# A change to a kernel

A Trainium2 kernel in Tile for eight cores. Each change is traced through the code before it is run; then its result is given, and at the end why.

## The inputs

The reference program's inputs, by name, type and shape, before any split over the cores:

~~~text
L0_attn_a_x: bfloat16 [2, 2048, 256]
L0_attn_a_w_qkv: bfloat16 [256, 768]
L0_attn_a_w_out: bfloat16 [256, 256]
L0_attn_a_pos_bias: bfloat16 [44, 16]
L0_attn_a_scale_embed: bfloat16 [44, 16]
L0_attn_a_if_gain: bfloat16 [16]
L0_attn_b_Wqkv: bfloat16 [256, 768]
L0_attn_b_Wo: bfloat16 [256, 256]
L0_ffn_W1: bfloat16 [8, 1024, 256]
L0_ffn_b1: bfloat16 [8, 1024]
L0_ffn_W2: bfloat16 [8, 256, 1024]
L0_ffn_b2: bfloat16 [8, 256]
~~~

## The kernel

This version passes the check below.

~~~python
import numpy as np
import ml_dtypes
import concourse.bass as bass
from concourse import mybir
BF = mybir.dt.bfloat16
F32 = mybir.dt.float32
AF = mybir.ActivationFunctionType
ALU = mybir.AluOpType
GROUP = [list(range(8))]
DIAG = [128, 96, 384]
EPS = 1e-5
LO, HI = 1e-26, 1e26
def input_shard_spec():
    w = ("core_a", "core_b", "hbm")
    return {
        "L0_ffn_W1": (w, None, None),
        "L0_ffn_b1": (w, None),
        "L0_ffn_W2": (w, None, None),
        "L0_ffn_b2": (w, None),
    }
def _consts():
    p = np.arange(128)
    c = {}
    c["ident"] = np.eye(128)
    e = np.arange(16)
    c["hmask"] = np.concatenate([p[:, None] // 16 + 8 * ct == e[None, :] for ct in range(2)], 1).astype(float)
    c["pmask"] = ((p[:, None] // 16) % 2 == np.arange(2)[None, :]).astype(float)
    gs = np.zeros((128, 128))
    gm = np.zeros((128, 2))
    for h in range(16):
        gs[h, p // 16 == h % 8] = 1.0
        gm[h, h // 8] = 1.0
    c["gsel"] = gs
    c["gmask"] = gm
    return c
BANKS = [[0, 1, 2], [3, 4, 10], [5, 6, 7], [8, 9]]
def _rope():
    inv = 1.0 / 10000.0 ** (np.arange(0, 16, 2, dtype=np.float32) / 16)
    fr = np.outer(np.arange(2048, dtype=np.float32), inv)
    emb = np.concatenate([fr, fr], -1)
    e = np.arange(128) % 16
    tab = np.stack([np.cos(emb).T[e], np.sin(emb).T[e]], 1)
    return tab.reshape(128, 2, 4, 512).transpose(2, 0, 1, 3)
def kernel(tc, ins, outs):
    nc = tc.nc
    bf = ml_dtypes.bfloat16
    cdict = _consts()
    offs, n = {}, 0
    for k, v in cdict.items():
        offs[k] = (n, n + v.shape[1])
        n += v.shape[1]
    cb_dram = nc.inline_tensor(np.concatenate(list(cdict.values()), 1).astype(bf), name="cbf")
    rope_dram = nc.inline_tensor(_rope().astype(bf), name="crope")
    indc = np.zeros((11, 4, 3))
    for b, gs in enumerate(BANKS):
        for u, g in enumerate(gs):
            indc[g, b, u] = 1.0
    ind_dram = nc.inline_tensor(indc.astype(bf), name="cind")
    fl = np.ones((8, 128, 2), np.float32)
    for r in (0, 4):
        fl[r, :, 0] = 0.0
        fl[r, :96, 1] = 0.0
    flag_dram = nc.inline_tensor(fl, name="cflag")
    deltas = list(range(41)) + DIAG
    tt = np.arange(512).reshape(4, 128).T
    neg_dram = nc.inline_tensor(np.where(tt[:, :, None] < np.array(deltas), -1e30, 0.0).astype(np.float32), name="cneg")
    x_d = ins["L0_attn_a_x"].rearrange("b t c -> (b t) c")
    out_d = outs[0].rearrange("b t c -> (b t) c")
    pid = nc.sync.partition_id()
    pidv = nc.vector.partition_id()
    with tc.sbuf_pool(name="per", bufs=1) as per, tc.sbuf_pool(name="wk", bufs=2) as wk, \
            tc.psum_pool(name="psm", bufs=1) as psm, \
            tc.tile_pool(name="dr", bufs=1, space=bass.MemoryType.DRAM) as dr:
        cnt = [0]
        state = {"mm": [6, 7, 0, 1], "i": 0}
        def bank(b, shape, dt=F32):
            cnt[0] += 1
            return psm.tile(shape, dt, name=f"ps{cnt[0]}", offset=2048 * b)
        def mm(shape, dt=F32):
            l = state["mm"]
            state["i"] += 1
            return bank(l[state["i"] % len(l)], shape, dt)
        def AP(t, dims):
            return bass.AP(tensor=t.tensor, offset=t.offset, ap=[list(t.ap[0])] + dims)
        xb = per.tile([128, 7, 256], BF, name="xb")
        hs = nc.s_assert_within((pid * 512 + 3712) & 4095, 0, 3712,
                                skip_runtime_bounds_check_because="a multiple of 512 plus 128, modulo 4096, is at most 3712")
        nc.sync.dma_start(out=xb[:, 0:3, :], in_=x_d[bass.ds(hs, 384), :].rearrange("(n p) c -> p n c", p=128))
        x_own = x_d[bass.ds(pid * 512, 512), :].rearrange("(n p) c -> p n c", p=128)
        nc.sync.dma_start(out=xb[:, 3:4, :], in_=x_own[:, 0:1, :])
        nc.sync.dma_start(out=xb[:, 4:7, :], in_=x_own[:, 1:4, :])
        flg = per.tile([128, 2], F32, name="flg")
        nc.sync.dma_start(out=flg[:], in_=flag_dram[bass.ds(pid, 1), :, :].rearrange("o p c -> (o p) c"))
        cb = per.tile([128, n], BF, name="cb")
        nc.scalar.dma_start(out=cb[:], in_=cb_dram[:, :])
        wa = per.tile([128, 2, 768], BF, name="wa")
        nc.scalar.dma_start(out=wa[:], in_=ins["L0_attn_a_w_qkv"].rearrange("(k p) n -> p k n", p=128))
        sem_in = per.tile([44, 16], BF, name="sem_in")
        nc.scalar.dma_start(out=sem_in[:], in_=ins["L0_attn_a_scale_embed"][:, :])
        warm = per.tile([1, 1], F32, name="warm")
        nc.vector.memset(warm[:], 0.0)
        nc.scalar.activation(warm[:], warm[:], AF.Exp)
        pbx = per.tile([11, 4, 32], BF, name="pbx")
        nc.vector.memset(pbx[:], 0.0)
        pb_d = ins["L0_attn_a_pos_bias"]
        for par in range(2):
            nc.sync.dma_start(out=pbx[5 * par:5 * par + 5, :, 0:16], in_=pb_d[0:40, :].rearrange("(g j u) h -> u g j h", g=5, u=2)[par])
        nc.sync.dma_start(out=pbx[10:11, :, 0:16], in_=pb_d[40:44, :].rearrange("(o j) h -> o j h", o=1))
        ind = per.tile([11, 4, 3], BF, name="ind")
        nc.sync.dma_start(out=ind[:], in_=ind_dram[:, :, :])
        gain = per.tile([16, 1], BF, name="gain")
        nc.sync.dma_start(out=gain[:], in_=ins["L0_attn_a_if_gain"].rearrange("(a b) -> a b", b=1))
        z = wk.tile([128, 2688], BF, name="Ph", bufs=3)
        nc.gpsimd.memset(z[:], 0.0)
        Dm = [dr.tile([128, 2688], BF, name=f"Dm{i}") for i in range(4)]
        Dh = dr.tile([40, 1280], BF, name="Dh")
        nc.sync.dma_start(out=Dh[:, :], in_=z[0:40, 0:1280])
        nc.sync.dma_start(out=Dm[0][:, :], in_=z[:])
        w12 = wk.tile([128, 2, 2048], BF, name="every")
        w1 = w12[:, 0, :].rearrange("p (a b) -> p a b", a=8)
        w2 = w12[:, 1, :].rearrange("p (a b) -> p a b", a=2)
        nc.sync.dma_start(out=w1, in_=ins["L0_ffn_W1"].rearrange("g (k p) n -> p (g k) n", p=128))
        nc.sync.dma_start(out=w2, in_=ins["L0_ffn_W2"].rearrange("g (k p) n -> p (g k) n", p=128))
        wo_raw = per.tile([128, 2, 256], BF, name="wo_raw")
        nc.sync.dma_start(out=wo_raw[:], in_=ins["L0_attn_a_w_out"].rearrange("(k p) n -> p k n", p=128))
        b1n = per.tile([8, 128], BF, name="b1n")
        nc.sync.dma_start(out=b1n[:], in_=ins["L0_ffn_b1"].rearrange("g (k p) -> (g k) p", p=128))
        b2 = per.tile([1, 256], BF, name="b2")
        nc.sync.dma_start(out=b2[:], in_=ins["L0_ffn_b2"][:, :])
        wbq = per.tile([128, 2, 768], BF, name="wbq")
        nc.sync.dma_start(out=wbq[:], in_=ins["L0_attn_b_Wqkv"].rearrange("(k p) n -> p k n", p=128))
        tabs = per.tile([128, 2, 512], BF, name="tabs")
        nc.sync.dma_start(out=tabs[:], in_=rope_dram[bass.ds(pid & 3, 1), :, :, :].rearrange("o p s t -> (o p) s t"))
        wob = per.tile([128, 2, 256], BF, name="wob")
        nc.sync.dma_start(out=wob[:], in_=ins["L0_attn_b_Wo"].rearrange("(k p) n -> p k n", p=128))
        for i in range(1, 4):
            nc.sync.dma_start(out=Dm[i][:, :], in_=z[:])
        def C(k):
            return cb[:, offs[k][0]:offs[k][1]]
        ident = C("ident")
        nhalf = per.tile([128, 8], F32, name="nhalf")
        nc.vector.memset(nhalf[:], -0.5)
        ones1 = per.tile([1, 168], BF, name="ones1")
        nc.vector.memset(ones1[:], 1.0)
        zrow = per.tile([1, 272], BF, name="zrow")
        nc.vector.memset(zrow[:], 0.0)
        onec = per.tile([128, 1], BF, name="onec")
        nc.vector.memset(onec[:], 1.0)
        kT = per.tile([128, 2, 896], BF, name="kT")
        qe = per.tile([128, 2, 600], BF, name="qe")
        qo = per.tile([128, 2, 600], BF, name="qo")
        for t_ in (qe, qo):
            nc.vector.memset(t_[:, :, 0:40], 0.0)
            nc.vector.memset(t_[:, :, 548:600], 0.0)
        VB = [per.tile([128, 4, 16, 17], BF, name=f"VB{c}") for c in range(4)]
        V = per.tile([128, 12, 16, 17], BF, name="V")
        nc.gpsimd.memset(V[:, :, :, 16:17], 1.0)
        for c in range(4):
            nc.gpsimd.memset(VB[c][:, :, :, 16:17], 1.0)
        pmf = per.tile([128, 2], F32, name="pmf")
        nc.gpsimd.tensor_copy(pmf[:], C("pmask"))
        recs = per.tile([128, 8, 16], F32, name="recs")
        okt = per.tile([128, 8, 16], BF, name="okt")
        x1 = per.tile([128, 4, 256], F32, name="x1")
        x2 = per.tile([128, 4, 256], F32, name="x2")
        M = per.tile([128, 2, 256], BF, name="M")
        bM = per.tile([1, 256], BF, name="bM")
        woa = per.tile([128, 2, 256], BF, name="woa")
        def ln_stats(xs, nb, nm):
            st = wk.tile([128, nb, 6], F32, name="st" + nm)
            mv = wk.tile([128, nb, 2], F32, name="mv" + nm)
            for b in range(nb):
                nc.vector.bn_stats(st[:, b, :], xs(b))
            for b in range(nb):
                nc.vector.bn_aggr(mv[:, b, :], st[:, b, :])
            ve = wk.tile([128, nb], F32, name="ve" + nm)
            nc.vector.tensor_scalar(ve[:], mv[:, :, 1], EPS, None, op0=ALU.add)
            return mv, ve
        def rstd(ve, nb, nm):
            rs = wk.tile([128, nb], F32, name="rs" + nm)
            nc.gpsimd.tensor_tensor(rs[:], ve[:], nhalf[:, 0:nb], op=ALU.pow)
            return rs
        def copy(act, dst, src):
            (nc.scalar.copy if act else nc.vector.tensor_copy)(dst, src)
        xT = per.tile([128, 2, 896], BF, name="xT")
        lnA = {}
        def stats_a(bl, nm):
            mv, ve = ln_stats(lambda b: xb[:, bl[b], :], len(bl), nm)
            rs = rstd(ve, len(bl), nm)
            for i, b in enumerate(bl):
                lnA[b] = (mv[:, i, 0:1], rs[:, i:i + 1])
        def norm_a(bl):
            tps = []
            for b, act in bl:
                xn = wk.tile([128, 256], BF, name="xna", bufs=4)
                nc.vector.tensor_scalar(xn[:], xb[:, b, :], *lnA[b], op0=ALU.subtract, op1=ALU.mult)
                tp = mm([128, 2, 128], BF)
                for k in range(2):
                    nc.tensor.transpose(tp[:, k, :], xn[:, 128 * k:128 * k + 128], ident)
                if act:
                    nc.scalar.copy(xT[:, :, 128 * b:128 * b + 128], tp[:])
                else:
                    tps.append((b, tp))
            for b, tp in tps:
                nc.vector.tensor_copy(xT[:, :, 128 * b:128 * b + 128], tp[:])
        def qproj(ct, a, b):
            ps = mm([128, 512])
            for k in range(2):
                nc.tensor.matmul(ps[:, 0:b - a], lhsT=wa[:, k, 128 * ct:128 * ct + 128], rhs=xT[:, k, 384 + a:384 + b], start=(k == 0), stop=(k == 1))
            copy(a > 0, qe[:, ct, 40 + a:40 + b], ps[:, 0:b - a])
            return lambda: nc.scalar.copy(qo[:, ct, 39 + a:39 + b], ps[:, 0:b - a])
        def kproj(ct, a, b, parts):
            ps = mm([128, 512])
            for k in range(2):
                nc.tensor.matmul(ps[:, 0:b - a], lhsT=wa[:, k, 256 + 128 * ct:384 + 128 * ct], rhs=xT[:, k, a:b], start=(k == 0), stop=(k == 1))
            return [lambda u=u, v=v: nc.scalar.copy(kT[:, ct, u:v], ps[:, u - a:v - a]) for (u, v) in parts]
        def vproj(b):
            a, nt = (128 * b, 128) if b < 7 else ((384 - 96 + 128 * (b - 7), 128) if b < 11 else (344, 40))
            ps = mm([128, 256])
            for k in range(2):
                nc.tensor.matmul(ps[0:nt, :], lhsT=xT[:, k, a:a + nt], rhs=wa[:, k, 512:768], start=(k == 0), stop=(k == 1))
            src = ps[0:nt, :].rearrange("p (h d) -> p h d", d=16)
            if b in (0, 1, 2, 7, 11):
                f = 1 if b == 7 else 0
                nc.scalar.activation(V[0:nt, b, :, 0:16], src, AF.Copy, scale=flg[0:nt, f:f + 1])
            else:
                nc.scalar.copy(V[0:nt, b, :, 0:16], src)
        wse = per.tile([128, 2, 44, 16], BF, name="wse")
        def prep_wse():
            sprep = per.tile([44, 8, 16], BF, name="sprep")
            nc.gpsimd.tensor_copy(sprep[:], AP(sem_in[:], [[0, 8], [1, 16]]))
            seps = mm([128, 64])
            nc.tensor.matmul(seps[:, 0:44], lhsT=sprep[:].rearrange("p a b -> p (a b)"), rhs=ident[0:44, 0:44], start=True, stop=True)
            sew = per.tile([128, 44], F32, name="sew")
            def scale():
                nc.vector.tensor_scalar(sew[:], seps[:, 0:44], 1.0, 0.25, op0=ALU.add, op1=ALU.mult)
            def rest():
                for ct in range(2):
                    nc.gpsimd.tensor_tensor(wse[:, ct], AP(C("hmask")[:, 16 * ct:16 * ct + 16], [[0, 44], [1, 16]]), AP(sew[:], [[1, 44], [0, 16]]), op=ALU.mult)
                for b in (0, 1, 2, 7, 11):
                    f = 1 if b == 7 else 0
                    nc.gpsimd.tensor_scalar(V[:, b, :, 16], V[:, b, :, 16], flg[:, f:f + 1], None, op0=ALU.mult)
            return scale, rest
        def prep_ffn():
            w2T = wk.tile([128, 8, 256], BF, name="w2T", bufs=1)
            for o8 in range(8):
                tp = mm([128, 2, 128], BF)
                for k in range(2):
                    nc.tensor.transpose(tp[:, k, :], w2[:, k, 128 * o8:128 * o8 + 128], ident)
                nc.scalar.copy(w2T[:, o8, :].rearrange("p (a b) -> p a b", a=2), tp[:])
            b1p = mm([128, 8], BF)
            nc.tensor.transpose(b1p[:], b1n[:], ident[0:8, 0:8])
            b1T = per.tile([128, 8], BF, name="b1T")
            nc.scalar.copy(b1T[:], b1p[:])
            yield
            for k in range(2):
                ps = mm([128, 256])
                for o8 in range(8):
                    nc.tensor.matmul(ps[:], lhsT=w1[:, o8, 128 * k:128 * k + 128], rhs=w2T[:, o8, :], start=(o8 == 0), stop=(o8 == 7))
                nc.scalar.copy(M[:, k, :], ps[:])
                yield
            ps = mm([1, 256])
            for o8 in range(8):
                nc.tensor.matmul(ps[:], lhsT=b1T[:, o8:o8 + 1], rhs=w2T[:, o8, :], start=(o8 == 0), stop=False)
                if o8 == 3:
                    yield
            nc.tensor.matmul(ps[:], lhsT=ident[0:1, 0:1], rhs=b2[:], start=False, stop=True)
            nc.scalar.copy(bM[:], ps[:])
        def prep_woa():
            gps = mm([128, 2])
            nc.tensor.matmul(gps[:], lhsT=C("gsel")[0:16, :], rhs=grhs[:], start=True, stop=True)
            gv = per.tile([128, 2], F32, name="gv")
            nc.scalar.copy(gv[:], gps[:])
            for k in range(2):
                nc.scalar.activation(woa[:, k, :], wo_raw[:, k, :], AF.Copy, scale=gv[:, k:k + 1])
        bMb = per.tile([128, 256], F32, name="bMb")
        def prep_bmb():
            ps = mm([128, 256])
            nc.tensor.matmul(ps[:], lhsT=ones1[:, 0:128], rhs=bM[:], start=True, stop=True)
            nc.scalar.copy(bMb[:], ps[:])
        wrot = per.tile([128, 2, 2, 16, 16], BF, name="wrot")
        grhs = per.tile([16, 2], BF, name="grhs")
        def prep_gain():
            gf = per.tile([16, 1], F32, name="gf")
            nc.gpsimd.tensor_copy(gf[:], gain[:])
            nc.gpsimd.tensor_scalar(grhs[:], C("gmask")[0:16, :], gf[:, 0:1], None, op0=ALU.mult)
        def prep_wrot():
            for k in range(2):
                src = wbq[:, k, 0:512].rearrange("p (w h d) -> p w h d", d=16, w=2)
                nc.gpsimd.tensor_scalar(wrot[:, k, :, :, 0:8], src[:, :, :, 8:16], -1.0, None, op0=ALU.mult)
                nc.gpsimd.tensor_copy(wrot[:, k, :, :, 8:16], src[:, :, :, 0:8])
        Phs, prods, pts = {}, {}, {}
        Phh = per.tile([40, 80, 16], BF, name="Phh")
        def products(i, ct, fine=False):
            n0 = 168 if i == 0 else 128
            s_lo = -40 if i == 0 else 128 * i
            d = n0 - 128
            prod = wk.tile([128, 44, 168], BF, name="prod", bufs=3)
            prods[i, ct] = prod
            kd = kT[:, ct, 384 + 128 * i - 128:384 + 128 * i]
            qd = qe[:, ct, 40 + 128 * i:168 + 128 * i]
            if d:
                nc.gpsimd.memset(prod[:, 41:44, 0:d], 0.0)
            nc.gpsimd.tensor_tensor(prod[:, 41:43, d:n0], AP(qd, [[0, 2], [1, 128]]), AP(kd, [[32, 2], [1, 128]]), op=ALU.mult)
            nc.gpsimd.tensor_tensor(prod[:, 43, d:n0], qd, kT[:, ct, 128 * i:128 + 128 * i], op=ALU.mult)
            for par in range(2):
                ns = 21 - par
                qs = (qe, qo)[par][:, ct, s_lo + 40:s_lo + 40 + n0]
                kk = kT[:, ct, 384 + s_lo:384 + s_lo + n0]
                pieces = [(nc.vector, 0, 8), (nc.vector, 8, ns)]
                if ct == 1 and par == 1:
                    pieces = [(nc.gpsimd, 16, 20), (nc.vector, 0, 8), (nc.vector, 8, 16)]
                if fine:
                    pieces = [(e, j, min(j + 4, b_)) for (e, a_, b_) in pieces for j in range(a_, b_, 4)]
                for (eng, j0, j1) in pieces:
                    eng.tensor_tensor(prod[:, par + 2 * j0:par + 2 * j1 - 1:2, 0:n0],
                                      bass.AP(tensor=qs.tensor, offset=qs.offset + 2 * j0, ap=[list(qs.ap[0]), [2, j1 - j0], [1, n0]]),
                                      AP(kk, [[0, j1 - j0], [1, n0]]), op=ALU.mult)
                    if eng is nc.vector:
                        yield
        SLOTS = [[8 * g + 2 * j for j in range(4)] for g in range(5)] + [[8 * g + 2 * j + 1 for j in range(4)] for g in range(5)] + [[40, 41, 42, 43]]
        scs, pTs = {}, {}
        def scores(i, ct):
            n0 = 168 if i == 0 else 128
            if ct == 0:
                scs[i] = [bank(2 + b, [128, 3, 168]) for b in range(4)]
                pTs[i] = wk.tile([128, 11, 168], BF, name="pT", bufs=1)
                for b in range(4):
                    nc.tensor.matmul(scs[i][b][:].rearrange("p a b -> p (a b)"), lhsT=pbx[:].rearrange("g a b -> g (a b)"), rhs=AP(ind[:, b, :], [[1, 3], [0, 168]]), start=True, stop=False, skip_group_check=True)
            for b, gs in enumerate(BANKS):
                for u, g in enumerate(gs):
                    for j, sl in enumerate(SLOTS[g]):
                        nc.tensor.matmul(scs[i][b][32 * j:32 * j + 16, u, 0:n0], lhsT=wse[:, ct, sl, :], rhs=prods[i, ct][:, sl, 0:n0],
                                         start=False, stop=(ct == 1), skip_group_check=True, tile_position=(0, 32 * j))
                if ct == 1:
                    for u, g in enumerate(gs):
                        if u == 0 and g != gs[-1] and gs[1] == g + 1:
                            m = 3 if gs[-1] == g + 2 else 2
                            nc.scalar.activation(pTs[i][:, g:g + m, 0:n0], scs[i][b][:, 0:m, 0:n0], AF.Exp)
                        elif g == 10:
                            nc.scalar.activation(pTs[i][:, g, 0:n0], scs[i][b][:, u, 0:n0], AF.Exp)
        def scores_late(i):
            pTs[i] = wk.tile([128, 11, 168], BF, name="pT", bufs=1)
            for b, gs in enumerate(BANKS):
                sc = bank(5, [128, 3, 168])
                nc.tensor.matmul(sc[:].rearrange("p a b -> p (a b)"), lhsT=pbx[:].rearrange("g a b -> g (a b)"), rhs=AP(ind[:, b, :], [[1, 3], [0, 168]]), start=True, stop=False, skip_group_check=True)
                for ct in range(2):
                    for u, g in enumerate(gs):
                        for j, sl in enumerate(SLOTS[g]):
                            nc.tensor.matmul(sc[32 * j:32 * j + 16, u, 0:128], lhsT=wse[:, ct, sl, :], rhs=prods[i, ct][:, sl, 0:128],
                                             start=False, stop=(ct == 1), skip_group_check=True, tile_position=(0, 32 * j))
                    if ct == 0:
                        yield
                m = 2 if gs[-1] == 10 else len(gs)
                nc.scalar.activation(pTs[i][:, gs[0]:gs[0] + m, 0:128], sc[:, 0:m, 0:128], AF.Exp)
                if m < len(gs):
                    nc.scalar.activation(pTs[i][:, 10, 0:128], sc[:, m, 0:128], AF.Exp)
                yield
        def to_keys(i, bks=(0, 1), act=True):
            jobs = [("m", 40 if i == 0 else 0, 128, bks)]
            if i == 0:
                jobs.append(("h", 0, 40, (6, 7)))
            todo = []
            for (nm, lo, nt, bb) in jobs:
                pts[i, nm] = pt = wk.tile([nt, 704], BF, name="pt" + nm)
                tp = [bank(b_, [128, 8, 4, 32], BF) for b_ in bb]
                for u, gs in enumerate(([0, 1, 2, 3, 4, 10], [5, 6, 7, 8, 9])):
                    for v, g in enumerate(gs):
                        nc.tensor.transpose(tp[u][0:nt, v].rearrange("p a b -> p (a b)"), pTs[i][:, g, lo:lo + nt], ident)
                copy(act, AP(pt[:], [[128, 5], [32, 4], [1, 16]]), tp[0][0:nt, 0:5, :, 0:16])
                copy(act, AP(pt[:, 640:704], [[16, 4], [1, 16]]), tp[0][0:nt, 5, :, 0:16])
                copy(act, AP(pt[:, 16:704], [[128, 5], [32, 4], [1, 16]]), tp[1][0:nt, 0:5, :, 0:16])
                hold = Phh
                if nm == "m":
                    hold = Phs[i] = wk.tile([128, 168, 16], BF, name="Ph", bufs=3)
                todo.append((Dm[i][:, :] if nm == "m" else Dh[:, :], 2688 if nm == "m" else 1280, pt, nt, hold))
            for (dram, pitch, pt, nt, hold) in todo:
                sk = bass.AP(tensor=dram.tensor, offset=dram.offset, ap=[[pitch + 16, nt], [1, 656]])
                nc.sync.dma_start(out=sk, in_=pt[0:nt, 0:656])
            for (dram, pitch, pt, nt, hold) in todo:
                nc.sync.dma_start(out=hold[:].rearrange("p t h -> p (t h)"), in_=dram)
        xg = per.tile([128, 4, 2, 128], BF, name="xg")
        def attn_out(src, wo, xres, xdst, nm, bk, act, ok=None):
            rec = recs[:, ok] if ok is not None else wk.tile([128, 16], F32, name="rec" + nm)[:]
            nc.vector.reciprocal(rec, src[:, :, 16])
            at = wk.tile([128, 16, 16], BF, name="at" + nm)
            nc.vector.tensor_tensor(at[:], src[:, :, 0:16], AP(rec, [[1, 16], [0, 16]]), op=ALU.mult)
            yield
            tp = bank(bk, [128, 2, 128], BF)
            for k in range(2):
                nc.tensor.transpose(tp[:, k, :], at[:, 8 * k:8 * k + 8, :].rearrange("p a b -> p (a b)"), ident)
            aT = wk.tile([128, 2, 128], BF, name="aT" + nm)
            copy(act, aT[:], tp[:])
            yield
            ps = bank(bk, [128, 256])
            for k in range(2):
                nc.tensor.matmul(ps[:], lhsT=aT[:, k, :], rhs=wo[:, k, :], start=(k == 0), stop=(k == 1))
            nc.vector.tensor_tensor(xdst, ps[:], xres, op=ALU.add)
        def ffn_blk(x, dst, nm, bk, act):
            mv, ve = ln_stats(lambda b: x, 1, nm)
            xc = wk.tile([128, 256], BF, name="xc" + nm)
            nc.vector.tensor_scalar(xc[:], x, mv[:, 0, 0:1], None, op0=ALU.subtract)
            rs = rstd(ve, 1, nm)
            yield
            x1b = wk.tile([128, 256], F32, name="xb" + nm)
            nc.gpsimd.tensor_tensor(x1b[:], x, bMb[:], op=ALU.add)
            tp = bank(bk, [128, 2, 128], BF)
            for k in range(2):
                nc.tensor.transpose(tp[:, k, :], xc[:, 128 * k:128 * k + 128], ident)
            xT_ = wk.tile([128, 2, 128], BF, name="fT" + nm)
            copy(act, xT_[:], tp[:])
            yield
            ps = bank(bk, [128, 256])
            for k in range(2):
                nc.tensor.matmul(ps[:], lhsT=xT_[:, k, :], rhs=M[:, k, :], start=(k == 0), stop=(k == 1))
            nc.vector.scalar_tensor_tensor(out=dst, in0=ps[:], scalar=rs[:, 0:1], in1=x1b[:], op0=ALU.mult, op1=ALU.add)
        QM = per.tile([128, 4, 2, 2, 128], BF, name="QM")
        KT = [per.tile([128, 4, 2, 128], BF, name=f"KT{c}") for c in range(4)]
        acc = [per.tile([128, 16, 17], F32, name=f"acc{q}") for q in range(4)]
        accd = set()
        arrived = {}
        def gather(dst, src):
            with tc.collective(replica_groups=GROUP, shared_outs=[dst[:]], sems=1) as cc:
                (recv,) = cc.sems
                cc.remote_dma_broadcast_einops(dst[:], src, remote_sem=recv, repeat="R p f -> S p R f")
                cc.wait_inc(recv, 16, acquire=[dst[:]])
        def rope_mm(c, w, bk):
            ps = bank(bk, [128, 2, 2, 128])
            for ct in range(2):
                for k in range(2):
                    o_ = 256 * w + 128 * ct
                    nc.tensor.matmul(ps[:, 0, ct, :], lhsT=wbq[:, k, o_:o_ + 128], rhs=xg[:, c, k, :], start=(k == 0), stop=(k == 1))
                for k in range(2):
                    nc.tensor.matmul(ps[:, 1, ct, :], lhsT=wrot[:, k, w, 8 * ct:8 * ct + 8, :].rearrange("p a b -> p (a b)"),
                                     rhs=xg[:, c, k, :], start=(k == 0), stop=(k == 1))
            return ps
        def rope_ew(c, ps, dst):
            m_ = wk.tile([128, 2, 2, 128], BF, name="ropem")
            for s in range(2):
                nc.vector.tensor_tensor(m_[:, s], ps[:, s], AP(tabs[:, s, 128 * c:128 * c + 128], [[0, 2], [1, 128]]), op=ALU.mult)
            nc.vector.tensor_tensor(dst, m_[:, 0], m_[:, 1], op=ALU.add)
        def chain(i):
            bk = 6 + i % 2
            Wd = wk.tile([128, 3, 16, 17], BF, name="Wd")
            for di in range(3):
                vb = {0: 2, 1: 7, 2: 0}[di] + i
                pp_ = pts[i, "m"][:, 656 + 16 * di:672 + 16 * di]
                nc.gpsimd.tensor_tensor(Wd[:, di], V[:, vb], AP(pp_, [[1, 16], [0, 17]]), op=ALU.mult)
            yield
            o = bank(bk, [128, 16, 17])
            of = o[:].rearrange("p h e -> p (h e)")
            for di in range(3):
                nc.tensor.matmul(of, lhsT=ident, rhs=Wd[:, di].rearrange("p h e -> p (h e)"), start=(di == 0), stop=False, skip_group_check=True)
            yield
            for h in range(16):
                if i == 0:
                    nc.tensor.matmul(o[0:40, h, :], lhsT=Phh[:, 40:80, h], rhs=V[0:40, 11, h, :], start=False, stop=False, skip_group_check=True)
                else:
                    nc.tensor.matmul(o[0:40, h, :], lhsT=Phs[i - 1][:, 128:168, h], rhs=V[:, 2 + i, h, :], start=False, stop=False, skip_group_check=True)
            yield
            for h in range(16):
                nc.tensor.matmul(o[:, h, :], lhsT=Phs[i][:, 0:128, h], rhs=V[:, 3 + i, h, :], start=False, stop=(h == 15), skip_group_check=True)
                if h == 7 and i >= 2:
                    yield
            yield
            yield from post(i, o, i)
        def post(i, o, ok=None):
            bk = 6 + i % 2
            act = i <= 1
            yield from attn_out(o, woa, xb[:, 3 + i, :], x1[:, i, :], "A", bk, act, ok)
            yield from ffn_blk(x1[:, i, :], x2[:, i, :], "f", bk, act)
            mv, ve = ln_stats(lambda b: x2[:, i, :], 1, "g")
            rs = rstd(ve, 1, "g")
            yield
            xn = wk.tile([128, 256], BF, name="xng")
            nc.vector.tensor_scalar(xn[:], x2[:, i, :], mv[:, 0, 0:1], rs[:, 0:1], op0=ALU.subtract, op1=ALU.mult)
            yield
            tp = bank(bk, [128, 2, 128], BF)
            for k in range(2):
                nc.tensor.transpose(tp[:, k, :], xn[:, 128 * k:128 * k + 128], ident)
            copy(act, xg[:, i], tp[:])
            yield
            kv = wk.tile([128, 512], BF, name="kv")
            every = wk.tile([128, 8, 512], BF, name="every")
            psv = bank((0, 4, bk, bk)[i], [128, 256])
            if i < 2:
                ps = rope_mm(i, 1, bk)
            for k in range(2):
                nc.tensor.matmul(psv[:], lhsT=xg[:, i, k, :], rhs=wbq[:, k, 512:768], start=(k == 0), stop=(k == 1))
            if i >= 2:
                copy(act, kv[:, 256:512], psv[:])
                yield
                ps = rope_mm(i, 1, bk)
            rope_ew(i, ps, kv[:, 0:256].rearrange("p (a b) -> p a b", a=2))
            if i < 2:
                copy(act, kv[:, 256:512], psv[:])
            arrived[i] = every
            gather(every, kv[:])
            yield
            ps = rope_mm(i, 0, 1 if i == 0 else bk)
            qr = wk.tile([128, 2, 128], BF, name="qr")
            rope_ew(i, ps, qr[:])
            for par in range(2):
                nc.vector.tensor_scalar(QM[:, i, :, par, :], qr[:], pmf[:, par:par + 1], None, op0=ALU.mult)
        base = nc.s_assert_within(pidv & 4, 0, 4, skip_runtime_bounds_check_because="only bit 2 is kept")
        def unpack(c, parts=(0, 1)):
            if 0 in parts:
                nc.vector.tensor_copy(KT[c][:].rearrange("p s a t -> p s (a t)"), arrived[c][:, bass.ds(base, 4), 0:256])
            if 1 in parts:
                nc.vector.tensor_copy(VB[c][:, :, :, 0:16], arrived[c][:, bass.ds(base, 4), 256:512].rearrange("p s (h d) -> p s h d", d=16))
        tile_no = [0]
        bg = []
        def stream(passes):
            tiles = []
            for n_, (q, ks, last) in enumerate(passes):
                tl = [(c, ct, gp, sp) for c in ks for ct in range(2) for gp in range(2) for sp in range(2)]
                ps_ = {"q": q, "bank": 4 + n_ % 2, "last": last}
                tiles += [(ps_, t, j == 0, j == len(tl) - 1) for j, t in enumerate(tl)]
            pend = []
            def flush(ps_, t, first, last, pt):
                c, ct, gp, sp = t
                q = ps_["q"]
                if first:
                    ps_["O"] = bank(ps_["bank"], [128, 16, 17])
                    nc.tensor.matmul(ps_["O"][:].rearrange("p h e -> p (h e)"), lhsT=ones1[:, 0:128], rhs=zrow[:], start=True, stop=False, skip_group_check=True)
                O = ps_["O"]
                for u in range(2):
                    for s in range(2):
                        for par in range(2):
                            h = 8 * ct + 2 * (2 * gp + u) + par
                            nc.tensor.matmul(O[:, h, :], lhsT=pt[:, u, s, par, :], rhs=VB[c][:, 2 * sp + s, h, :],
                                             start=False, stop=(last and u + s + par == 3), skip_group_check=True)
                if last:
                    if q in accd:
                        nc.vector.tensor_tensor(acc[q][:], O[:], acc[q][:], op=ALU.add)
                    elif not ps_["last"]:
                        nc.vector.tensor_copy(acc[q][:], O[:])
                        accd.add(q)
                    if ps_["last"]:
                        bg.append(tail(q, src=acc[q] if q in accd else O))
            for (ps_, t, first, last) in tiles:
                c, ct, gp, sp = t
                st = bank(2 * (tile_no[0] % 2), [128, 2, 2, 2, 128])
                tile_no[0] += 1
                for s in range(2):
                    for u in range(2):
                        p0 = 32 * (2 * gp + u)
                        nc.tensor.matmul(st[:, u, s], lhsT=KT[c][p0:p0 + 32, 2 * sp + s, ct, :],
                                         rhs=QM[p0:p0 + 32, ps_["q"], ct], start=True, stop=True)
                pt = wk.tile([128, 2, 2, 2, 128], BF, name="pb", bufs=4)
                nc.scalar.activation(pt[:], st[:], AF.Exp, scale=0.25)
                pend.append((ps_, t, first, last, pt))
                if len(pend) > 2:
                    flush(*pend.pop(0))
                yield
            while pend:
                flush(*pend.pop(0))
        def tail(q, fast=True, src=None):
            bk = 6 + q % 2
            act = q == 3
            x3 = wk.tile([128, 256], F32, name="x3")
            yield from attn_out(src or acc[q], wob, x2[:, q, :], x3[:], "B", bk, act, 4 + q if fast else None)
            w = 258 if fast and q == 3 else 256
            fin = wk.tile([128, 258], BF, name="fin")
            if w > 256:
                nc.gpsimd.memset(fin[:, 256:258], 0.0)
                cl = wk.tile([128, 8, 16], F32, name="cl", bufs=1)
                nc.vector.tensor_scalar(cl[:], recs[:], LO, HI, op0=ALU.max, op1=ALU.min)
                nc.vector.tensor_tensor(okt[:], cl[:], recs[:], op=ALU.is_equal)
                nc.vector.tensor_reduce(fin[:, 256:257], okt[:].rearrange("p a b -> p (a b)"), mybir.AxisListType.X, ALU.min)
            yield from ffn_blk(x3[:], fin[:, 0:256], "t", bk, act)
            ev = wk.tile([128, 8, w], BF, name="every")
            gather(ev, fin[:, 0:w])
            yield
            if w > 256:
                arrived["ok"] = ev
            nc.sync.dma_start(out=out_d[:, :].rearrange("(r i p) c -> i p r c", r=8, p=128)[q], in_=ev[:, :, 0:256])
        def shifted_a(i, Vd, pbrow, neg):
            sc = bank(0, [128, 2, 512])
            for b in range(2):
                nc.tensor.matmul(sc[:, b, 0:352], lhsT=ones1[:, 0:128], rhs=pbrow[:, 352 * b:352 * b + 352], start=True, stop=False, skip_group_check=True)
            for ct in range(2):
                for sl, dl in enumerate(deltas):
                    pr = wk.tile([128, 256], BF, name="xng")
                    k0 = 384 + 128 * i - dl
                    nc.vector.tensor_tensor(pr[:, 0:128], qe[:, ct, 40 + 128 * i:168 + 128 * i], kT[:, ct, k0:k0 + 128], op=ALU.mult)
                    c0 = 16 * (sl % 22)
                    nc.tensor.matmul(sc[:, sl // 22, c0:c0 + 16], lhsT=pr[:, 0:128], rhs=wse[:, ct, sl, :], start=False, stop=(ct == 1), skip_group_check=True)
            ss = wk.tile([128, 44, 16], F32, name="prod", bufs=3)
            for b in range(2):
                nc.vector.tensor_tensor(ss[:, 22 * b:22 * b + 22], sc[:, b, 0:352].rearrange("p (s h) -> p s h", h=16),
                                        AP(neg[:, i, 22 * b:22 * b + 22], [[1, 22], [0, 16]]), op=ALU.add)
            mx = wk.tile([128, 16], F32, name="recA")
            nc.vector.tensor_reduce(mx[:], ss[:].rearrange("p s h -> p h s"), mybir.AxisListType.X, ALU.max)
            nc.vector.tensor_tensor(ss[:], ss[:], AP(mx[:], [[0, 44], [1, 16]]), op=ALU.subtract)
            nc.scalar.activation(ss[:], ss[:], AF.Exp)
            o = wk.tile([128, 16, 17], F32, name="every")
            for sl, dl in enumerate(deltas):
                vs = wk.tile([128, 16, 17], BF, name="pb", bufs=4)
                r0 = 384 + 128 * i - dl
                nc.sync.dma_start(out=vs[:].rearrange("p h e -> p (h e)"), in_=Vd[r0:r0 + 128, :])
                pv = o if sl == 0 else wk.tile([128, 16, 17], F32, name="Wd")
                nc.vector.tensor_tensor(pv[:], vs[:], AP(ss[:, sl, :], [[1, 16], [0, 17]]), op=ALU.mult)
                if sl:
                    nc.vector.tensor_tensor(o[:], o[:], pv[:], op=ALU.add)
            return o
        def shifted_b(q):
            O = bank(4, [128, 16, 17])
            nc.tensor.matmul(O[:].rearrange("p h e -> p (h e)"), lhsT=ones1[:, 0:128], rhs=zrow[:], start=True, stop=False, skip_group_check=True)
            for h in range(16):
                ct, p0, par = h // 8, 32 * ((h % 8) // 2), h % 2
                S = bank(0, [128, 4, 512])
                for c in range(4):
                    nc.tensor.matmul(S[:, c].rearrange("p (s t) -> p s t", s=4), lhsT=QM[p0:p0 + 32, q, ct, par, :], rhs=KT[c][p0:p0 + 32, :, ct, :], start=True, stop=True)
                mx = wk.tile([128, 1], F32, name="mxB")
                nc.vector.tensor_reduce(mx[:], S[:].rearrange("p c t -> p (c t)"), mybir.AxisListType.X, ALU.max)
                nc.vector.tensor_scalar(mx[:], mx[:], -0.25, None, op0=ALU.mult)
                pq = wk.tile([128, 2048], BF, name="Ph", bufs=3)
                nc.scalar.activation(pq[:], S[:].rearrange("p c t -> p (c t)"), AF.Exp, bias=mx[:, 0:1], scale=0.25)
                pk = wk.tile([128, 16, 128], BF, name="Ph", bufs=3)
                for u in range(2):
                    tp = bank(5 + u, [128, 8, 128], BF)
                    for j in range(8):
                        nc.tensor.transpose(tp[:, j, :], pq[:, 1024 * u + 128 * j:1024 * u + 128 * j + 128], ident)
                    nc.vector.tensor_copy(pk[:, 8 * u:8 * u + 8, :], tp[:])
                for j in range(16):
                    nc.tensor.matmul(O[:, h, :], lhsT=pk[:, j, :], rhs=VB[j // 4][:, j % 4, h, :], start=False, stop=(j == 15), skip_group_check=True)
            nc.vector.tensor_copy(acc[q][:], O[:])
        def shifted():
            Vd = dr.tile([896, 272], BF, name="Vd")
            nc.sync.dma_start(out=Vd[:, :].rearrange("(n p) c -> p n c", p=128), in_=V[:, 0:7].rearrange("p n h e -> p n (h e)"))
            neg = wk.tile([128, 4, 44], F32, name="Ph", bufs=3)
            nc.sync.dma_start(out=neg[:], in_=neg_dram[:, :, :])
            nf = wk.tile([128, 1], F32, name="mxB")
            nc.vector.tensor_scalar(nf[:], flg[:, 0:1], -1.0, 1.0, op0=ALU.mult, op1=ALU.add)
            nc.vector.tensor_scalar(neg[:], neg[:], nf[:, 0:1], None, op0=ALU.mult)
            pbrow = wk.tile([1, 704], BF, name="pT", bufs=1)
            nc.sync.dma_start(out=pbrow[:], in_=pb_d[:, :].rearrange("(o j) h -> o (j h)", o=1))
            for i in range(4):
                run(post(i, shifted_a(i, Vd, pbrow, neg)))
                unpack(i)
            for q in range(4):
                shifted_b(q)
                run(tail(q, False))
        def run(g, k=1000):
            for _ in range(k):
                if next(g, "end") == "end":
                    return False
            return True
        with tc.manual_schedule(engines={mybir.EngineType.PE, mybir.EngineType.Activation, mybir.EngineType.DVE,
                                         mybir.EngineType.Pool, mybir.EngineType.SP}):
            state["mm"] = [6, 7, 0, 1, 2, 3, 4]
            scale, rest = prep_wse()
            wps = bank(5, [128, 512])
            for _ in range(10):
                nc.tensor.matmul(wps[:], lhsT=z[:, 0:128], rhs=z[:, 0:512], start=True, stop=True)
            stats_a([2, 1, 0, 3, 4], "a")
            scale()
            stats_a([5, 6], "b")
            rest()
            norm_a([(3, True), (4, True), (2, True), (0, False), (1, True), (5, False), (6, True)])
            kqs = []
            for ct in range(2):
                kc = kproj(ct, 0, 512, [(256, 512), (0, 256)])
                kc[0]()
                qproj(ct, 0, 256)()
                kqs.append(kc[1])
            for f in kqs:
                f()
            run(products(0, 0))
            for b in (11, 3, 2, 7, 0):
                vproj(b)
            for ct in range(2):
                kproj(ct, 512, 896, [(512, 896)])[0]()
                qproj(ct, 256, 512)()
            state["mm"] = [6, 7, 0, 1]
            run(products(0, 1))
            prep_wrot()
            prep_gain()
            junk = wk.tile([128, 1], BF, name="junk", bufs=1)
            nc.vector.tensor_copy(junk[:], cb[:, bass.ds(base, 1)])
            scores(0, 0)
            pf = prep_ffn()
            run(pf, 1)
            ch = [chain(i) for i in range(4)]
            run(products(1, 0))
            state["mm"] = [6, 7]
            scores(0, 1)
            to_keys(0)
            run(products(1, 1))
            run(ch[0], 1)
            scores(1, 0)
            run(pf, 1)
            prep_woa()
            scores(1, 1)
            to_keys(1)
            run(products(2, 0))
            run(products(2, 1))
            run(pf)
            prep_bmb()
            p3 = products(3, 0, True)
            run(p3, 6)
            def go(*steps):
                for c in steps:
                    run(ch[c], 1)
            state["mm"] = [0, 1, 2, 3]
            go(0, 0, 0, 0, 0)
            for b in (4, 8, 1):
                vproj(b)
            go(1, 0, 1, 0, 0, 1, 1, 0, 1, 0, 1, 0, 1, 0, 1)
            scores(2, 0)
            go(1)
            scores(2, 1)
            to_keys(2)
            for b in (5, 9, 6, 10):
                vproj(b)
            go(2)
            unpack(0, [0])
            go(1)
            unpack(0, [1])
            def wait_tile(n_):
                while tile_no[0] < n_:
                    yield
            def side():
                yield from p3
                yield from products(3, 1)
                yield from scores_late(3)
                to_keys(3, (5, 5), False)
            def main():
                yield from ch[1]
                yield from wait_tile(tile_no[0] + 4)
                unpack(1)
                yield from wait_tile(9)
                yield from ch[2]
                yield from wait_tile(tile_no[0] + 6)
                unpack(2)
                yield from wait_tile(24)
                yield from ch[3]
                yield from wait_tile(tile_no[0] + 6)
                unpack(3)
            bg += [side(), main()]
            def pump():
                for g in bg[:2]:
                    if not run(g, 1):
                        bg.remove(g)
            for _ in stream([(0, [0, 1], False), (1, [0, 1, 2], False), (0, [2, 3], True), (1, [3], True),
                             (2, [0, 1, 2, 3], True), (3, [0, 1, 2, 3], True)]):
                pump()
            while bg:
                pump()
            ps = bank(7, [1, 8])
            nc.tensor.matmul(ps[:], lhsT=onec[:], rhs=arrived["ok"][:, :, 256], start=True, stop=True)
            bad = per.tile([1, 1], mybir.dt.int32, name="bad")
            sm = per.tile([1, 1], F32, name="sm")
            nc.vector.tensor_reduce(sm[:], ps[:], mybir.AxisListType.X, ALU.add)
            nc.vector.tensor_scalar(bad[:], sm[:], 1023.5, None, op0=ALU.is_lt)
        rb = nc.values_load(bad[0:1, 0:1], min_val=0, max_val=1, skip_runtime_bounds_check_because="the result of a comparison")
        with tc.If(rb > 0):
            shifted()
~~~

## The check

Each version is built for the chip and then run in the instruction-level simulator with its race detector on. The run must end, and the outputs must be finite and agree with the reference within bounds. A version can fail by a data race, a semaphore race, a deadlock, NaN or inf, wrong values, a read of memory that it has not written, or a refusal by the build. The simulator fills memory that was never written with NaN and refuses most reads of bytes that still belong to an earlier tile. Tile gives a tile its slot at its first write; tiles of one tag take their slots in the order in which the code first writes them, while other ready work may be reordered; a deadlock over slots is found when the kernel is built.

## Change 1, to the kernel above

~~~diff
--- before.py
+++ after.py
@@ -326,7 +326,7 @@
                 scs[i] = [bank(2 + b, [128, 3, 168]) for b in range(4)]
                 pTs[i] = wk.tile([128, 11, 168], BF, name="pT", bufs=1)
                 for b in range(4):
-                    nc.tensor.matmul(scs[i][b][:].rearrange("p a b -> p (a b)"), lhsT=pbx[:].rearrange("g a b -> g (a b)"), rhs=AP(ind[:, b, :], [[1, 3], [0, 168]]), start=True, stop=False, skip_group_check=True)
+                    nc.tensor.matmul(scs[i][b][:, :, 0:n0], lhsT=pbx[:].rearrange("g a b -> g (a b)"), rhs=AP(ind[:, b, :], [[1, 3], [0, n0]]), start=True, stop=False, skip_group_check=True)
             for b, gs in enumerate(BANKS):
                 for u, g in enumerate(gs):
                     for j, sl in enumerate(SLOTS[g]):
@@ -339,11 +339,13 @@
                             nc.scalar.activation(pTs[i][:, g:g + m, 0:n0], scs[i][b][:, 0:m, 0:n0], AF.Exp)
                         elif g == 10:
                             nc.scalar.activation(pTs[i][:, g, 0:n0], scs[i][b][:, u, 0:n0], AF.Exp)
+                if b == 1:
+                    yield
         def scores_late(i):
             pTs[i] = wk.tile([128, 11, 168], BF, name="pT", bufs=1)
             for b, gs in enumerate(BANKS):
                 sc = bank(5, [128, 3, 168])
-                nc.tensor.matmul(sc[:].rearrange("p a b -> p (a b)"), lhsT=pbx[:].rearrange("g a b -> g (a b)"), rhs=AP(ind[:, b, :], [[1, 3], [0, 168]]), start=True, stop=False, skip_group_check=True)
+                nc.tensor.matmul(sc[:, :, 0:128], lhsT=pbx[:].rearrange("g a b -> g (a b)"), rhs=AP(ind[:, b, :], [[1, 3], [0, 128]]), start=True, stop=False, skip_group_check=True)
                 for ct in range(2):
                     for u, g in enumerate(gs):
                         for j, sl in enumerate(SLOTS[g]):
@@ -482,22 +484,22 @@
             yield
             kv = wk.tile([128, 512], BF, name="kv")
             every = wk.tile([128, 8, 512], BF, name="every")
-            psv = bank((0, 4, bk, bk)[i], [128, 256])
-            if i < 2:
+            psv = bank(bk if i else 0, [128, 256])
+            if i == 0:
                 ps = rope_mm(i, 1, bk)
             for k in range(2):
                 nc.tensor.matmul(psv[:], lhsT=xg[:, i, k, :], rhs=wbq[:, k, 512:768], start=(k == 0), stop=(k == 1))
-            if i >= 2:
+            if i:
                 copy(act, kv[:, 256:512], psv[:])
                 yield
                 ps = rope_mm(i, 1, bk)
             rope_ew(i, ps, kv[:, 0:256].rearrange("p (a b) -> p a b", a=2))
-            if i < 2:
+            if i == 0:
                 copy(act, kv[:, 256:512], psv[:])
             arrived[i] = every
             gather(every, kv[:])
             yield
-            ps = rope_mm(i, 0, 1 if i == 0 else bk)
+            ps = rope_mm(i, 0, bk)
             qr = wk.tile([128, 2, 128], BF, name="qr")
             rope_ew(i, ps, qr[:])
             for par in range(2):
@@ -679,45 +681,63 @@
             prep_gain()
             junk = wk.tile([128, 1], BF, name="junk", bufs=1)
             nc.vector.tensor_copy(junk[:], cb[:, bass.ds(base, 1)])
-            scores(0, 0)
+            run(scores(0, 0))
             pf = prep_ffn()
             run(pf, 1)
             ch = [chain(i) for i in range(4)]
             run(products(1, 0))
             state["mm"] = [6, 7]
-            scores(0, 1)
+            run(scores(0, 1))
             to_keys(0)
             run(products(1, 1))
             run(ch[0], 1)
-            scores(1, 0)
+            run(scores(1, 0))
             run(pf, 1)
             prep_woa()
-            scores(1, 1)
+            run(scores(1, 1))
             to_keys(1)
             run(products(2, 0))
             run(products(2, 1))
             run(pf)
             prep_bmb()
+            state["mm"] = [0, 1, 2, 3]
+            for b in (4, 8, 1):
+                vproj(b)
             p3 = products(3, 0, True)
             run(p3, 6)
             def go(*steps):
                 for c in steps:
                     run(ch[c], 1)
-            state["mm"] = [0, 1, 2, 3]
-            go(0, 0, 0, 0, 0)
-            for b in (4, 8, 1):
-                vproj(b)
-            go(1, 0, 1, 0, 0, 1, 1, 0, 1, 0, 1, 0, 1, 0, 1)
-            scores(2, 0)
+            def keep_warm(k):
+                wps_ = bank(1, [128, 512])
+                for _ in range(k):
+                    nc.tensor.matmul(wps_[:], lhsT=ident, rhs=wa[:, 0, 0:512], start=True, stop=True)
             go(1)
-            scores(2, 1)
-            to_keys(2)
+            go(0, 0, 0, 0)
+            keep_warm(3)
+            go(0)
+            s20, s21 = scores(2, 0), scores(2, 1)
+            run(s20, 1)
+            go(0)
+            run(s20)
+            go(1, 0)
+            keep_warm(2)
+            go(0)
+            run(s21)
+            go(1, 1)
+            keep_warm(2)
+            go(0, 1, 0, 1)
+            keep_warm(1)
+            go(0, 1)
+            to_keys(2, (2, 3))
+            go(0, 1)
+            keep_warm(2)
+            go(1)
+            state["mm"] = [0, 2, 3, 4]
             for b in (5, 9, 6, 10):
                 vproj(b)
             go(2)
-            unpack(0, [0])
-            go(1)
-            unpack(0, [1])
+            unpack(0)
             def wait_tile(n_):
                 while tile_no[0] < n_:
                     yield
@@ -728,7 +748,7 @@
                 to_keys(3, (5, 5), False)
             def main():
                 yield from ch[1]
-                yield from wait_tile(tile_no[0] + 4)
+                yield from wait_tile(8)
                 unpack(1)
                 yield from wait_tile(9)
                 yield from ch[2]
~~~

### Trace

1. Hunks in order.
 - `scores`: the bias matmul writes `[:, :, 0:n0]` of banks 2-5, and the function becomes a generator with a yield after b=1.
 - `scores_late`: the bias matmul into bank 5 is narrowed to 128 columns.
 - `post`: for i=1, `psv` moves from bank 4 to bank 7 and gains a yield; the q rope for i=0 moves from bank 1 to bank 6.
 - Schedule: `run(scores(...))`; vproj 4, 8, 1 earlier; `keep_warm` matmuls into bank 1; scores of block 2 woven into chains 0 and 1; `to_keys(2, (2, 3))`; mm list `[0, 2, 3, 4]`; one whole `unpack(0)`.
 - `main`: `wait_tile(8)` before `unpack(1)`.

2. Narrowed bias, block 0: n0=168, so the same columns as before. Blocks 1 and 2: n0=128, out [128,3,128] with row step 168, rhs `[[1, 3], [0, n0]]` is 3x128 = 384 columns, within one bank. lhsT is 4*32 = 128 columns, so all partitions are written. Does anything read columns 128-167? The exps read `0:n0`, and `to_keys` reads `lo:lo+nt` = 0:128 for i>0. The 16-column score matmuls write `u, 0:n0`, exactly columns whose bits the start matmul set, so they accumulate. As the Trainium skill's PSUM page says, start clears the bits over the whole bank, and only one start is issued per bank here. `scores_late` reads and writes 0:128 throughout. Nothing uncovered is read.

3. Generator conversion: is any call left undriven? Blocks 0 and 1 use `run(scores(..))`. Block 2: `s20` runs to its yield after b=1, then `run(s20)`, then `run(s21)`. `scs[2]` and `pTs[2]` are set on the first step of s20, before s21 starts. All four bias matmuls precede the first yield. Every group is therefore issued.

4. Chain 0 count. Yields: Wd, o, heads, main (4); attn_out 2; ffn 2; post 3; gather 1, so 12 yields and 13 steps. Step 1 is `run(ch[0], 1)`; `go(0, 0, 0, 0)` gives 2-5; then 6 (before s20), 7, 8, 9, 10, 11, 12, 13. Step 12 performs `gather`, step 13 writes `QM[:, 0]` and ends. Both precede `unpack(0)` and the stream, so `arrived[0]` exists.

5. Chain 1 now has 13 yields, 14 steps. Its `go` steps: 1, 2, 3-4, 5-6, 7, 8, 9. Five remain for the stream. Is KT[1] written before use? The pump follows each tile: pumps 1-3 do steps 10-12, pump 4 does the rope and `gather(1)`, pump 5 does QM[1] and falls into `wait_tile(8)`. At pump 8, tile_no is 8, so `unpack(1)` is issued. Pass 0 uses c=0 in tiles 1-8 and c=1 from tile 9; `KT[1]` is written just in time. QM[1] is needed only from tile 17. Then `wait_tile(9)` starts chain 2 at pump 9, and its 14 remaining steps end at pump 22; `unpack(2)` comes at pump 28, while c=2 first appears in tile 33. No tile reads early.

6. Bank sequence for a PE cycle: a deadlock comes if PE has to write an old tile after first writing a newer one in the same bank. Banks 2-5 belong to `scs[2]` from the first step of s20 through s21. PE work between: chain 0 in bank 6, chain 1 in bank 7, keep_warm in bank 1. `psv` for i=0 is bank 0, at step 12, after s21. Nothing enters 2-5.
 After s21, `to_keys(2)` takes 2 and 3, whose last readers are exps already traced. vproj 5, 9, 6, 10 take one each of 0, 2, 3, 4; their previous readers are copies or exps issued earlier. Stream tiles take 0-1 and 2-3, O takes 4.

7. Bank 7 for i=1: `psv` is written, `copy(act, kv[:, 256:512], psv[:])` reads it, and only then `rope_mm(i, 1, bk)` is first written. The q rope follows `rope_ew`. For i=0, the k rope in bank 6 is consumed by `rope_ew` before step 13 writes bank 6 again. The Tile dependency by bank orders PE after ScalarE or VectorE, so there is no collision.

8. Bank 5: `scores_late` against O of pass 1, which is in bank 5. Side has 5 yields of p3, 4 of products(3,1), 8 of scores_late: pumps 1-17, and `to_keys(3, (5, 5))` at pump 18. Pass 1's first tile, 17, is flushed during tile 19. The p3 lead of six is unchanged, so bank 5 stays ordered. The two tiles of (5,5) are not a cycle, since the copies out of the first are on VectorE and need only the first transposes.

9. Slots. `prod` bufs=3: (3,0) takes the slot of (1,1), which scores(1,1) has already read in PE order; (3,1) takes the slot of (2,0) after s20. `pT` bufs=1: pTs[2] is first written in s21, after `to_keys(1)`; pTs[3] after `to_keys(2)`. `ptm` bufs=2: pts[2] replaces pts[0], last read in chain 0 step 1 and by its DMA. `Ph`: Phs[2] replaces z; Phs[3] replaces Phs[0], last read in chain 1 step 3. `Wd`: chain 1's takes the second slot before chain 0 step 2; chain 2's takes the first after chain 0 step 2. `every`: every0 beside w12; every1 after `run(pf)` finished with w12; every2 after `unpack(0)`, every3 after `unpack(1)`. None of these forms a cycle.

10. V contents. Chain 1 step 1 reads V 3, 8, 1: 3 came from the early group and 8, 1 from the moved `for b in (4, 8, 1)`, now before `go(1)`. Step 4 reads V[4], also there. The moved vproj draw banks from 0-3, whose earlier scs[1] and `to_keys(1)` uses are already traced. Chain 2 step 1 reads 4, 9, 2, with 9 from the second group just before it. The ones columns were memset and scaled long before. bMb and woa are ready before chain 0 steps 7 and 8.

11. keep_warm: lhsT `ident` 128x128 bf16, rhs `wa[:, 0, 0:512]` bf16, out 512 fp32, one bank, start each time; never read, and both operands were loaded at the start. Legal, and the next bank 1 tile starts its own group.

12. Collective order: each core traces gather 0, then `unpack(0)`, gather 1, `unpack(1)`, in the same order; each send precedes its dependent read. Where `wait_inc` sits is not printed, but nothing moved puts a receive ahead of its send.

13. Weighing: no fault found. The riskiest new access is tile 9's read of `KT[1]`, closed by `yield from wait_tile(8)` with `unpack(1)` in the pump before that tile. Residual risk lies in unseen collective waits. The forecast is that the version passes.

Verdict before the run: it passes the check (chance of passing: 88 in 100).

### Result

The version passed the check.

## Why change 1 passed

A near version deadlocked:

~~~text
concourse.bass_interp.DeadlockException: Deadlock detected!
Tile ps88_1188 (needed by I-1198, InstMatmult from kernel.py::491) is waiting for a slot of tag 'offset=8192 bytes=2048 bufs=1 align_bytes=32' of pool 'psm' (bufs=1); all of that tag's slots are held by ps87_1175.
If the tiles on a line above must be live at the same time, raise bufs= for their tag or give some of them another tag.
If tiles on the same bytes must be live at the same time, give one of them other bytes, for example with offset= or a larger ring window.
Core 0, ins I-1199, InstMatmult from kernel.py::491 deadlocked waiting for instruction I-1198, InstMatmult from kernel.py::491 to start in instruction I-1199
[cut]
~~~

From that version to this one:

~~~diff
--- before.py
+++ after.py
@@ -485,15 +485,15 @@
             kv = wk.tile([128, 512], BF, name="kv")
             every = wk.tile([128, 8, 512], BF, name="every")
-            psv = bank((0, 4, bk, bk)[i], [128, 256])
-            if i < 2:
+            psv = bank(bk if i else 0, [128, 256])
+            if i == 0:
                 ps = rope_mm(i, 1, bk)
             for k in range(2):
                 nc.tensor.matmul(psv[:], lhsT=xg[:, i, k, :], rhs=wbq[:, k, 512:768], start=(k == 0), stop=(k == 1))
-            if i >= 2:
+            if i:
                 copy(act, kv[:, 256:512], psv[:])
                 yield
                 ps = rope_mm(i, 1, bk)
             rope_ew(i, ps, kv[:, 0:256].rearrange("p (a b) -> p a b", a=2))
-            if i < 2:
+            if i == 0:
                 copy(act, kv[:, 256:512], psv[:])
             arrived[i] = every
@@ -749,5 +749,5 @@
             def main():
                 yield from ch[1]
-                yield from wait_tile(tile_no[0] + 4)
+                yield from wait_tile(8)
                 unpack(1)
                 yield from wait_tile(9)
~~~

The weakest place is `psv` of chain 1. After nine `go` steps it is issued at step 12, in the third pump of the stream. The `flush` of tile 1 runs during tile 3, just before that pump. It first writes pass 0's `ps_["O"]` in bank 4 and keeps it until tile 16's flush. `psv = bank(bk if i else 0, [128, 256])` puts chain 1's `psv` in bank 7, which only chain 1 uses then. `copy(act, kv[:, 256:512], psv[:])` frees it before `rope_mm(i, 1, bk)`.

The near version has `bank((0, 4, bk, bk)[i], [128, 256])`. The message places the wait at `offset=8192`, which is bank 4: `ps88` is needed by the matmul I-1198 and `ps87` holds the slot. By the diff's line numbers line 491 of the near version is the `psv` matmul, and only `i` = 1 takes bank 4 there, so `ps88` is chain 1's `psv`. `ps87` comes from the `bank` call just before it, which is the one for `O` in the `flush` of tile 1. `O`'s remaining matmuls stand behind I-1198 in the traced PE order, so `O` cannot be released. The rule comes from the code's one-slot banks and the message.

In the kernel before change 1 the bank 4 line is safe: chain 1 had ten `go` steps, so `psv` came in pump 2, before `O`.

On a chip. No chip run of this version is shown, and a pass in the simulator leaves that open.

The trace in hindsight. The forecast was right. Steps 5 and 7 carry it: the pump count, and bank 7 with `copy` before `rope_mm`. Step 6 says "O takes 4" without asking what chain 1's `psv` would meet there; step 1 had recorded its move to bank 7. Step 12 is false: "Where `wait_inc` sits is not printed". `gather` prints `cc.wait_inc(recv, 16, acquire=[dst[:]])` right after the broadcast; by default it executes nothing itself and holds later accesses of `dst`. Step 13's "unseen collective waits" repeats this. Its `wait_tile(8)` point holds: chain 1 ends at pump 5, so `tile_no[0] + 4` would give 9 and put `unpack(1)` after tile 9 (not run). The result settles the residual doubt about collectives in the check.

To carry over. When a change drops or adds a step of an interleaved generator, recount at which pump each PSUM tile is first written, and check that its single-slot bank is not held by an accumulator whose later matmuls follow on PE.
